# A change to a kernel

A Trainium2 kernel in Tile for eight cores. Each change is traced through the code before it is run; then its result is given, and at the end why.

## The inputs

From the reference program:

~~~python
kernel_name = 'mk_sandwich_d2_jaxref_r8_5852d9'
~~~

The reference program's inputs, by name, type and shape, before any split over the cores:

~~~text
L0_attn_x: bfloat16 [4, 512, 256]
L0_attn_Wq: bfloat16 [256, 2048]
L0_attn_Wk: bfloat16 [256, 2048]
L0_attn_Wv: bfloat16 [256, 2048]
L0_attn_Wo: bfloat16 [2048, 256]
L0_attn_betas: bfloat16 [1, 16, 1, 128]
L0_ffn_router_w: bfloat16 [8, 256]
L0_ffn_w_gate_up: bfloat16 [8, 256, 1024]
L0_ffn_w_down: bfloat16 [8, 512, 256]
L0_ffn_shared_gate_up: bfloat16 [256, 1024]
L0_ffn_shared_down: bfloat16 [512, 256]
L1_attn_Wq: bfloat16 [256, 256]
L1_attn_Wk: bfloat16 [256, 256]
L1_attn_Wv: bfloat16 [256, 256]
L1_attn_Wo: bfloat16 [256, 256]
L1_ffn_weight: bfloat16 [256, 256]
L1_ffn_scale_weight: bfloat16 [256]
L1_ffn_bias: bfloat16 [256]
~~~

## The kernel

This version passes the check below. Parts that the changes do not touch are left out, as marked.

~~~python
import contextlib
import ml_dtypes
import numpy as np
import concourse.bass as bass
import concourse.tile as tile
from concourse import mybir
F32 = mybir.dt.float32
BF16 = mybir.dt.bfloat16
F16 = mybir.dt.float16
ALU = mybir.AluOpType
ACTF = mybir.ActivationFunctionType
AX = mybir.AxisListType
PSUM = bass.MemoryType.PSUM
NH = 8
EPS = 1e-5
# ... lines 16 to 18 left out
    ab = ("core_a", "core_b")
    return {
        "L0_attn_x": (ab, None, None),
        "L0_attn_Wq": (None, "hbm"),
        "L0_attn_Wk": (None, "hbm"),
        "L0_attn_Wv": (None, "hbm"),
        "L0_attn_betas": (None, "hbm", None, None),
    }
def _consts():
    ident = np.eye(128, dtype=np.float32)
    p = np.arange(128)
    t = np.arange(64)
    mask = np.where(t[None, :] <= (p % 64)[:, None], 0.0, NEG).astype(np.float32)
    mask8 = np.tile(mask, (1, 8))
    ind = np.zeros((128, 4, 8), np.float32)
    for tt in range(4):
        for j in range(8):
            ind[:, tt, j] = ((tt * 128 + p) // 64 < j)
    cb = np.concatenate([ident, mask8, ind.reshape(128, 32)], axis=1).astype(ml_dtypes.bfloat16)
    tri = (p[:, None] < p[None, :]).astype(np.float32)
    base = np.tile(np.arange(512, dtype=np.float32)[None, :], (128, 1))
    ch = np.concatenate([ident, base, tri, np.ones((128, 128))], axis=1).astype(np.float16)
    return cb, ch
def kernel(tc: tile.TileContext, ins: dict, outs: list) -> None:
    nc = tc.nc
    out = outs[0]
    v, s, g, pe = nc.vector, nc.scalar, nc.gpsimd, nc.tensor
    cb_np, ch_np = _consts()
    cbd = nc.inline_tensor(cb_np)
    chd = nc.inline_tensor(ch_np)
    with tc.sbuf_pool(name="persist", bufs=1) as P, tc.sbuf_pool(name="small", bufs=4) as S, contextlib.ExitStack() as LATE, contextlib.ExitStack() as ATT:
        A = ATT.enter_context(tc.sbuf_pool(name="attn", bufs=1))
        W = ATT.enter_context(tc.sbuf_pool(name="work", bufs=2))
        x_sb = A.tile([128, 4, 256], BF16, name="x_sb")
        xsrc = ins["L0_attn_x"][0].rearrange("(t p) d -> p t d", p=128)
        nc.sync.dma_start(out=x_sb[:, 0:2, :], in_=xsrc[:, 0:2, :])
        nc.scalar.dma_start(out=x_sb[:, 2:4, :], in_=xsrc[:, 2:4, :])
        ch = P.tile([128, 128 + 512 + 256], F16, name="ch")
        nc.sync.dma_start(out=ch[:], in_=chd[:, :])
        cb = P.tile([128, 128 + 512 + 32], BF16, name="cb")
        ident16 = ch[:, 0:128]
        iota512 = ch[:, 128:640]
        tri16 = ch[:, 640:768]
        ones16 = ch[:, 768:896]
        identb = cb[:, 0:128]
        maskb = cb[:, 128:640]
        indb = cb[:, 640:672].rearrange("p (t j) -> p t j", t=4)
        def ldw(n, shape, src, pool=None, tag=None, bufs=None):
            kw = dict(tag=tag, bufs=bufs) if tag else {}
            w = (pool or P).tile(shape, BF16, name=n, **kw)
            nc.sync.dma_start(out=w[:], in_=src)
            return w
        pk2 = lambda a: a.rearrange("(p k) n -> p k n", k=2)
        big = dict(tag="w4k", bufs=7)
        wk = ldw("wk", [128, 2, 1024], pk2(ins["L0_attn_Wk"]), **big)
        nc.sync.dma_start(out=cb[:], in_=cbd[:, :])
        wq = ldw("wq", [128, 2, 1024], pk2(ins["L0_attn_Wq"]), **big)
        beta_bc = A.tile([128, 1024], BF16, name="beta_bc")
        bsrc = ins["L0_attn_betas"].rearrange("a h b d -> (a b) (h d)")
        nc.sync.dma_start(out=beta_bc[:], in_=bsrc.broadcast_to([128, 1024]))
        wv = ldw("wv", [128, 2, 1024], pk2(ins["L0_attn_Wv"]), **big)
        half = nc.sync.snap(nc.sync.partition_id() % 2)
        xres = P.tile([128, 2, 256], BF16, name="xres")
        xr = ins["L0_attn_x"][0].rearrange("(t j h r) d -> h t j r d", t=2, j=4, h=2, r=32)
        for t in range(2):
            nc.sync.dma_start(out=xres[:, t, :], in_=xr[bass.ds(half, 1), t].rearrange("a j r d -> (a j) r d"))
        wo = ldw("wo", [128, 16, 256], ins["L0_attn_Wo"].rearrange("(s p) n -> p s n", p=128))
        rw = ldw("rw", [8, 256], ins["L0_ffn_router_w"][:, :])
        sgu = ldw("sgu", [128, 2, 1024], pk2(ins["L0_ffn_shared_gate_up"]))
        sdn = ldw("sdn", [128, 4, 256], ins["L0_ffn_shared_down"].rearrange("(p c) n -> p c n", c=4))
        wgu, wdn = [], []
        def ldgu(e, pool=None, **kw):
            wgu.append(ldw(f"wgu{e}", [128, 2, 1024], pk2(ins["L0_ffn_w_gate_up"][e]), pool, **kw))
        def lddn(e, pool=None):
            wdn.append(ldw(f"wdn{e}", [128, 4, 256], ins["L0_ffn_w_down"][e].rearrange("(p c) n -> p c n", c=4), pool))
        l1w = []
        for i, n in enumerate(("L1_attn_Wk", "L1_attn_Wv", "L1_attn_Wq", "L1_attn_Wo", "L1_ffn_weight")):
            l1w.append(ldw(f"l1w{i}", [128, 2, 256], ins[n].rearrange("(k p) n -> p k n", p=128)))
        scw = P.tile([128, 2], BF16, name="scw")
        nc.sync.dma_start(out=scw[:], in_=ins["L1_ffn_scale_weight"].rearrange("(k p) -> p k", p=128), allow_slow_non_contiguous=True)
# ... lines 99 to 117 stand in the diff
            v.reciprocal(r[:], sd[:])
            return mv, r
# ... lines 120 to 127 stand in the diff
                c2 = S.tile([128, 1], F32, tag=f"cs{t}", name="cs")
                g.tensor_tensor(c2[:], csum[t][:], c[:], ALU.add)
                c = c2
            csum[t] = c
            if last:
                o = S.tile([128, 256], F32, tag="olast", name="olast")
                v.tensor_scalar(o[:], op, r[:], c[:], ALU.mult, ALU.subtract)
                v.tensor_tensor(xout, o[:], xin, ALU.add)
            else:
                v.scalar_tensor_tensor(xout, op, r[:], xin, ALU.mult, ALU.add)
        xnT = P.tile([128, 2, 512], F16, name="xnT")
        attT = P.tile([128, 8, NH, 64], BF16, name="attT")
        x1 = P.tile([128, 2, 256], F32, name="x1")
        xn2 = P.tile([128, 2, 256], F16, name="xn2")
        xn2T = P.tile([128, 2, 256], F16, name="xn2T")
        l1T = [P.tile([128, 2, 256], BF16, name=f"l1T{i}") for i in range(5)]
        rwT = P.tile([128, 2, 8], BF16, name="rwT")
        pgs = [P.tile([128, 512], F16, name=f"pg{t}") for t in range(2)]
        p1s = [P.tile([128, 512], F16, name=f"p1{t}") for t in range(2)]
        ohs = [P.tile([128, 8], F16, name=f"oh{t}") for t in range(2)]
        with (
# ... lines 149 to 160 stand in the diff
            s.activation(dummy[:], r[:], ACTF.Exp)
            qT = A.tile([128, NH, 512], BF16, name="qT")
            kT = A.tile([128, NH, 512], BF16, name="kT")
# ... lines 164 to 207 stand in the diff
                    for h in range(NH):
                        c0 = t * 64 + h * 8
                        pe.matmul(dp[:, c0 : c0 + 8], src[:, t, h, :], zb[:, h, :], start=True, stop=True, skip_group_check=True)
# ... lines 211 to 247 stand in the diff
                    nA[j] = A.tile([128, NH, 128], BF16, tag="nA", bufs=3, name="nA")
                for gg in range(2):
                    tiles = {j: PP.tile([128, 4, 128], F32, tag="pp", name="aps") for j in js}
                    for hh in range(4):
                        h = gg * 4 + hh
                        for j in js:
                            q0 = (j % 2) * 64
# ... lines 255 to 290 stand in the diff
                    for a in range(2):
                        c0 = t * 128 + a * 64
                        pe.matmul(sc[a * 64 : a * 64 + 64, h, :], qT[:, h, c0 : c0 + 64], kT[:, h, c0 : c0 + 64], start=False, stop=(h == NH - 1), skip_group_check=True)
                mx = S.tile([128, NH], F32, tag="mx", name="mx")
                v.tensor_reduce(mx[:], sc[:], AX.X, ALU.max)
                d = W.tile([128, NH, 64], F32, tag="d", bufs=1, name="d")
# ... lines 297 to 310 stand in the diff
                        pe.transpose(tp[q0 : q0 + 64, h, :], pn[q0 : q0 + 64, h, :], ident16[q0 : q0 + 64, q0 : q0 + 64])
                v.tensor_copy(pT[:, t], tp[:])
            def qnorm(t):
                for c in range(2):
                    bp = PP.tile([128, 4, 128], F32, tag="pp", name="bp")
# ... lines 316 to 347 stand in the diff
                v.tensor_copy(lg[:], lp[:])
                m8 = S.tile([128, 8], F32, tag="m8", name="m8")
                v.max(m8[:], lg[:])
                idx = S.tile([128, 8], mybir.dt.uint32, tag="idx", name="idx")
                v.max_index(idx[:], m8[:], lg[:])
                idf = S.tile([128, 1], F32, tag="idf", name="idf")
                v.tensor_copy(idf[:], idx[:, 0:1])
                oh = ohs[t]
                v.tensor_scalar(oh[:], iota512[:, 0:8], idf[:], None, ALU.is_equal)
                gt = S.tile([128, 1], F32, tag="gt", name="gt")
# ... lines 358 to 364 stand in the diff
                junk = S.tile([128, 8], F32, tag="junk", name="junk")
                rank = S.tile([128, 1], F32, tag="rank", name="rank")
                v.scalar_tensor_tensor(junk[:], rp[:], 1.0, oh[:], ALU.mult, ALU.mult, accum_out=rank[:])
                slot = S.tile([128, 1], F32, tag="slot", name="slot")
                v.scalar_tensor_tensor(slot[:], idf[:], 64.0, rank[:], ALU.mult, ALU.add)
# ... lines 370 to 421 stand in the diff
        xsT = P.tile([128, 2, 512], F16, name="xsT")
        sT = P.tile([128, 4, 2, 128], F16, name="sT")
        with (
            tc.tile_pool(name="p3", bufs=2, space=PSUM, reuse_waits="tile") as P3,
            tc.tile_pool(name="p3s", bufs=1, space=PSUM, reuse_waits="tile") as P3S,
        ):
            facc = [P3S.tile([128, 256], F32, name=f"facc{t}") for t in range(2)]
            for t in range(2):
                gp = P3.tile([128, 4, 128], F32, tag="gp", name="gps")
                up = P3.tile([128, 4, 128], F32, tag="up", name="ups")
                for c in range(4):
                    for ps, c0 in ((gp, 0), (up, 512)):
                        for k in range(2):
                            pe.matmul(ps[:, c, :], sgu[:, k, c0 + c : c0 + 512 : 4], xn2T[:, k, t * 128 : (t + 1) * 128], start=(k == 0), stop=(k == 1), skip_group_check=True)
                sg = W.tile([128, 512], BF16, tag="sg", name="sg")
                s.activation(sg[:], gp[:].rearrange("p c n -> p (c n)"), ACTF.Silu)
                hT = W.tile([128, 4, 128], BF16, tag="hT", name="hT")
                v.tensor_tensor(hT[:].rearrange("p c n -> p (c n)"), up[:].rearrange("p c n -> p (c n)"), sg[:], ALU.mult)
                for c in range(4):
                    pe.matmul(facc[t][:], hT[:, c, :], sdn[:, c, :], start=(c == 0), stop=False, skip_group_check=True)
            for k in range(2):
                xp = P3.tile([128, 512], F32, tag=("gp", "up")[k], name="xp")
                for t in range(2):
                    pe.matmul(xp[:], xn2[:, t, k::2], pgs[t][:], start=(t == 0), stop=(t == 1))
                (v.tensor_copy if k else s.copy)(xsT[:, k, :], xp[:])
            tp = P3S.tile([128, 4, 2, 128], F16, tag="tph", name="sTp")
            for i in range(4):
                for t in range(2):
                    pe.transpose(tp[:, i, t, :], p1s[t][:, i * 128 : (i + 1) * 128], ident16)
            v.tensor_copy(sT[:], tp[:])
            for i in range(4):
                gp = P3.tile([128, 512], F32, tag="gp", name="gp")
                up = P3.tile([128, 512], F32, tag="up", name="up")
                for ps, c in ((gp, 0), (up, 512)):
                    for k in range(2):
                        for a in range(2):
                            e = 2 * i + a
                            pe.matmul(ps[a * 64 : a * 64 + 64, :], xsT[:, k, e * 64 : e * 64 + 64], wgu[e][:, k, c : c + 512], start=(k == 0), stop=(k == 1), skip_group_check=True)
                sg = W.tile([128, 512], BF16, tag="sg", name="sg")
                s.activation(sg[:], gp[:], ACTF.Silu)
                hh = W.tile([128, 512], BF16, tag="hh", name="hh")
                v.tensor_tensor(hh[:], up[:], sg[:], ALU.mult)
                tp = P3S.tile([128, 4, 128], BF16, tag="tph", name="tph")
                for c in range(4):
                    pe.transpose(tp[:, c, :], hh[:, c::4], identb)
                hT = W.tile([128, 4, 128], BF16, tag="hT", name="hT")
                v.tensor_copy(hT[:], tp[:])
                op = P3S.tile([128, 256], F32, tag="oe", name="oe")
                for c in range(4):
                    for a in range(2):
                        pe.matmul(op[a * 64 : a * 64 + 64, :], hT[:, c, a * 64 : a * 64 + 64], wdn[2 * i + a][:, c, :], start=(c == 0), stop=(c == 3), skip_group_check=True)
                oe = W.tile([128, 256], BF16, tag="oeb", name="oeb")
                s.copy(oe[:], op[:])
                for t in range(2):
                    pe.matmul(facc[t][:], sT[:, i, t, :], oe[:], start=False, stop=(i == 3), skip_group_check=True)
            s.activation(dummy[:], sg[:, 0:1], ACTF.Sqrt, bias=epst[:], scale=0.0)
            for t in range(2):
                post_ln(facc[t][:], x1[:, t, :], x2[:, t, :], t)
        wkT, wvT, wqT, woT, wfT = l1T
        with tc.tile_pool(name="p4", bufs=1, space=PSUM, reuse_waits="tile") as P4:
            xn3 = W.tile([128, 2, 256], F16, name="xn3")
            xn3T = W.tile([128, 2, 256], F16, name="xn3T")
            def ln_T(src, dst, dstT):
                for t in range(2):
                    mv, r = stats([src[:, t, :]])
                    normalize(dst[:, t, :], src[:, t, :], mv, r, 0)
                    tp = P4.tile([128, 2, 128], F16, tag="tp", name="tp4")
                    for k in range(2):
                        pe.transpose(tp[:, k, :], dst[:, t, k * 128 : (k + 1) * 128], ident16)
                    v.tensor_copy(dstT[:, :, t * 128 : (t + 1) * 128], tp[:])
            ln_T(x2, xn3, xn3T)
            pr = []
            for i, w in enumerate((wkT, wvT, wqT)):
                ps = P4.tile([128, 2, 256], F32, name=f"l1p{i}")
                for m in range(2):
                    for k in range(2):
                        pe.matmul(ps[:, m, :], w[:, k, m * 128 : (m + 1) * 128], xn3T[:, k, :], start=(k == 0), stop=(k == 1), skip_group_check=True)
                pr.append(ps)
            ks = W.tile([128, 2, 256], F32, name="ks")
            kv = W.tile([128, 2, 256], F32, name="kv")
            ones = W.tile([128, 256], F32, name="ones")
            g.memset(ones[:], 1.0)
            cum = W.tile([128, 2, 256], F32, name="cum")
            for m in range(2):
                s.copy(ks[:, m, :], pr[0][:, m, :])
                v.tensor_tensor(kv[:, m, :], ks[:, m, :], pr[1][:, m, :], ALU.mult)
                v.tensor_tensor_scan(cum[:, m, :], ones[:], kv[:, m, :], 0.0, ALU.mult, ALU.add)
            mine = W.tile([128, 2, 8], F32, name="mine")
            v.tensor_copy(mine[:], cum[:].rearrange("p m (j r) -> p m j r", r=32)[:, :, :, 31])
            every = W.tile([128, 8, 16], F32, name="every")
            with tc.collective(replica_groups=[list(range(8))], shared_outs=[every[:]], sems=1) as cc:
                (recv,) = cc.sems
                inc = cc.remote_dma_broadcast_einops(every[:], mine[:].rearrange("p m j -> p (m j)"), remote_sem=recv, repeat="R p f -> S p R f")
# ... lines 515 to 518 left out
            off = W.tile([128, 2, 9], F32, name="off")
            g.memset(off[:], 0.0)
            v.tensor_copy(off[:, :, 1:9], every[:, bass.ds(peer, 1), :].rearrange("p a (m j) -> p (a m) j", m=2))
            tot = W.tile([128, 2, 256], F32, name="tot")
            for m in range(2):
                v.tensor_tensor(
                    tot[:, m, :].rearrange("p (j r) -> p j r", r=32),
                    cum[:, m, :].rearrange("p (j r) -> p j r", r=32),
                    off[:, m, bass.ds(vh, 8)].unsqueeze(2).broadcast_to([128, 8, 32]),
                    ALU.add,
                )
            vhat = W.tile([128, 2, 256], BF16, name="vhat")
            v.scalar_tensor_tensor(vhat[:], tot[:], 1.0 / 32, pr[2][:], ALU.mult, ALU.mult)
            for t in range(2):
# ... lines 533 to 535 left out
                post_ln(op[:], x2[:, t, :], x3[:, t, :], t)
            xn4 = W.tile([128, 2, 256], F16, name="xn4")
            xn4T = W.tile([128, 2, 256], F16, name="xn4T")
            ln_T(x3, xn4, xn4T)
            onesb = W.tile([1, 128], BF16, name="onesb")
            g.memset(onesb[:], 1.0)
            yalls = []
            for t in range(2):
# ... lines 544 to 547 left out
                y = W.tile([128, 256], BF16, name=f"y{t}")
                post_ln(op[:], x3[:, t, :], y[:], t, last=True)
                yalls.append(y)
            yall = [W.tile([128, 8, 256], BF16, name=f"yall{t}", bufs=1) for t in range(2)]
            orr = out.rearrange("b (t j h r) d -> t h b j r d", t=2, j=4, h=2, r=32)
            with tc.collective(replica_groups=[list(range(8))], shared_outs=[yall[0][:], yall[1][:]], sems=2) as cc:
                incs = [cc.remote_dma_broadcast_einops(yall[t][:], yalls[t][:], remote_sem=cc.sems[t], repeat="R p f -> S p R f") for t in range(2)]
# ... lines 555 to 559 left out
~~~

## The check

Each version is built for the chip and then run in the instruction-level simulator with its race detector on. The run must end, and the outputs must be finite and agree with the reference within bounds. A version can fail by a data race, a semaphore race, a deadlock, NaN or inf, wrong values, a read of memory that it has not written, or a refusal by the build. The simulator fills memory that was never written with NaN and refuses most reads of bytes that still belong to an earlier tile. Tile gives a tile its slot at its first write; tiles of one tag take their slots in the order in which the code first writes them, while other ready work may be reordered; a deadlock over slots is found when the kernel is built.

## Change 1, to the kernel above

~~~diff
--- before.py
+++ after.py
@@ -99,19 +99,27 @@
         bias1 = ldw("bias1", [1, 256], ins["L1_ffn_bias"].rearrange("(a n) -> a n", a=1))
         for e in range(4):
             ldgu(e, **big)
-            lddn(e)
+            if e < 3:
+                lddn(e)
         for e in range(4, 7):
             ldgu(e, **big)
         epst = P.tile([128, 1], F32, name="epst")
         v.memset(epst[:], EPS)
+        mhalf = P.tile([128, 1], F32, name="mhalf")
+        v.memset(mhalf[:], -0.5)
         dummy = P.tile([128, 1], F32, name="dummy")
-        def stats(srcs):
+        def stats(srcs, pool=False):
             n = len(srcs)
             mv = S.tile([128, n, 2], F32, tag="mv", name="mv")
             for i, a in enumerate(srcs):
                 st = S.tile([128, 6], F32, tag="st", name="st")
                 v.bn_stats(st[:], a)
                 v.bn_aggr(mv[:, i, :], st[:])
+            if pool:
+                r = S.tile([128, n], F32, tag="rs", name="rs")
+                g.tensor_scalar(r[:], mv[:, :, 1], 1.0, EPS, ALU.mult, ALU.add)
+                g.tensor_tensor(r[:], r[:], mhalf[:], ALU.pow)
+                return mv, r
             sd = S.tile([128, n], F32, tag="sd", name="sd")
             s.activation(sd[:], mv[:, :, 1], ACTF.Sqrt, bias=epst[:])
             r = S.tile([128, n], F32, tag="rs", name="rs")
@@ -120,8 +128,8 @@
         def normalize(dst, src, mv, r, i):
             v.tensor_scalar(dst, src, mv[:, i, 0:1], r[:, i : i + 1], ALU.subtract, ALU.mult)
         csum = [None, None]
-        def post_ln(op, xin, xout, t, last=False):
-            mv, r = stats([op])
+        def post_ln(op, xin, xout, t, last=False, pool=False):
+            mv, r = stats([op], pool)
             c = S.tile([128, 1], F32, tag=f"cs{t}", name="cs")
             g.tensor_tensor(c[:], mv[:, 0, 0:1], r[:], ALU.mult)
             if csum[t] is not None:
@@ -149,12 +157,14 @@
             tc.tile_pool(name="pp", bufs=4, space=PSUM) as PP,
             tc.tile_pool(name="pm", bufs=1, space=PSUM) as PM,
         ):
+            scf = P.tile([128, 2], F32, name="scf")
+            g.tensor_copy(scf[:], scw[:])
             s.activation(dummy[:], epst[:], ACTF.Sqrt)
             for t in range(4):
                 mv, r = stats([x_sb[:, t, :]])
                 xn = W.tile([128, 256], F16, tag="xn", bufs=2, name="xn")
                 normalize(xn[:], x_sb[:, t, :], mv, r, 0)
-                tp = PM.tile([128, 2, 128], F16, tag="tp", name="tp")
+                tp = PM.tile([128, 2, 128], F16, tag="tp", bufs=2, name="tp")
                 for k in range(2):
                     pe.transpose(tp[:, k, :], xn[:, k::2], ident16)
                 s.copy(xnT[:, :, t * 128 : (t + 1) * 128], tp[:])
@@ -164,44 +174,62 @@
             sk = A.tile([128, 4, NH, 128], BF16, name="sk")
             sqT = A.tile([128, 4, NH, 128], BF16, name="sqT")
             skT = A.tile([128, 4, NH, 128], BF16, name="skT")
+            vb = A.tile([128, 4, 1024], BF16, name="vb")
+            vd = A.tile([128, 4, 1024], BF16, name="vd")
             zb = A.tile([128, NH, 8], BF16, name="zb")
+            pT = A.tile([128, 4, NH, 64], F16, name="pT")
+            rk = A.tile([128, 4, NH], F32, name="rk")
+            nrk = A.tile([128, 4, NH], F32, name="nrk")
+            rqb = A.tile([128, 4, NH], BF16, name="rqb")
+            rq = A.tile([128, 4, NH], F32, name="rq")
+            obetab = A.tile([128, 1024], BF16, name="obetab")
+            betab = beta_bc
+            memp = [PM.tile([128, 4, 128], F32, name=f"memp{i}") for i in range(2)]
+            mems, nsk, nA = [None] * 8, [None] * 4, [None] * 8
             t4 = lambda a: a.rearrange("p (t n) -> p t n", t=4)
-            for h in range(NH):
+            def kproj(h):
                 ps = PP.tile([128, 512], F32, tag="pp", name="pk")
                 for k in range(2):
                     pe.matmul(ps[:], wk[:, k, h * 128 : (h + 1) * 128], xnT[:, k, :], start=(k == 0), stop=(k == 1))
-                e = W.tile([128, 512], BF16, tag="e", name="e")
+                e = W.tile([128, 512], BF16, tag="e", bufs=3, name="e")
                 s.activation(e[:], ps[:], ACTF.Exp)
+                e1 = W.tile([128, 512], BF16, tag="e1", name="e1")
                 if h % 4 == 3:
                     v.tensor_scalar(kT[:, h, :], ps[:], 1.0, None, ALU.add)
                 else:
                     s.activation(kT[:, h, :], ps[:], ACTF.Identity, bias=1.0)
-                e1 = W.tile([128, 512], BF16, tag="e1", name="e1")
                 v.tensor_scalar(e1[:], e[:], 1.0, None, ALU.min)
                 v.tensor_tensor(skT[:, :, h, :], t4(e1[:]), t4(kT[:, h, :]), ALU.max)
-                tp = PM.tile([128, 4, 128], BF16, tag="tp", name="tpk")
+            def ktrans(h):
+                tp = PM.tile([128, 4, 128], BF16, tag="tp", bufs=2, name="tpk")
                 for t in range(4):
                     pe.transpose(tp[:, t, :], skT[:, t, h, :], identb)
                 v.tensor_copy(sk[:, :, h, :], tp[:])
+            qe = [None] * NH
             def qproj(h):
                 ps = PP.tile([128, 512], F32, tag="pp", name="pq")
                 for k in range(2):
                     pe.matmul(ps[:], wq[:, k, h * 128 : (h + 1) * 128], xnT[:, k, :], start=(k == 0), stop=(k == 1))
-                s.copy(qT[:, h, :], ps[:])
-                e = W.tile([128, 512], BF16, tag="e", name="eq")
+                e = W.tile([128, 512], BF16, tag="e", bufs=3, name="eq")
                 s.activation(e[:], ps[:], ACTF.Exp)
-                q1 = W.tile([128, 512], BF16, tag="q1", name="q1")
+                if h % 2:
+                    s.copy(qT[:, h, :], ps[:])
+                else:
+                    v.tensor_copy(qT[:, h, :], ps[:])
+                q1 = W.tile([128, 512], BF16, tag="q1", bufs=3, name="q1")
                 g.tensor_scalar(q1[:], qT[:, h, :], 1.0, 1.0, ALU.mult, ALU.add)
+                qe[h] = (e, q1)
+            def qsig(h):
+                e, q1 = qe[h]
                 e1 = W.tile([128, 512], BF16, tag="e1", name="eq1")
                 v.tensor_scalar(e1[:], e[:], 1.0, None, ALU.min)
                 v.tensor_tensor(sqT[:, :, h, :], t4(q1[:]), t4(e1[:]), ALU.max)
-            qproj(0)
-            zp = PP.tile([128, NH, 8], F32, tag="pp", name="zp")
-            for h in range(NH):
-                for t in range(4):
-                    pe.matmul(zp[:, h, :], sk[:, t, h, :], indb[:, t, :], start=(t == 0), stop=(t == 3), skip_group_check=True)
-            v.tensor_scalar(zb[:], zp[:], 1.0 / 128, None, ALU.add)
-            qproj(1)
+            def zsums():
+                zp = PP.tile([128, NH, 8], F32, tag="pp", name="zp")
+                for h in range(NH):
+                    for t in range(4):
+                        pe.matmul(zp[:, h, :], sk[:, t, h, :], indb[:, t, :], start=(t == 0), stop=(t == 3), skip_group_check=True)
+                v.tensor_scalar(zb[:], zp[:], 1.0 / 128, None, ALU.add)
             def denominators(src, dst):
                 dp = PP.tile([128, 512], F32, tag="pp", name="dp")
                 for t in range(4):
@@ -211,37 +239,19 @@
                 for a in range(2):
                     w = dp[a * 64 : a * 64 + 64, a : a + 264].rearrange("p (t x) -> p t x", x=66)[:, :, 0:64]
                     v.reciprocal(dst[a * 64 : a * 64 + 64, :, :], w.rearrange("p t (h j) -> p t h j", j=8)[:, :, :, 0])
-            rk = A.tile([128, 4, NH], F32, name="rk")
-            denominators(skT, rk)
-            nrk = A.tile([128, 4, NH], F32, name="nrk")
-            v.tensor_scalar(nrk[:], rk[:], -1.0, None, ALU.mult)
-            nsk = [None] * 4
-            def mk_nsk(t):
+            def mk_nsk(t, eng):
                 nsk[t] = A.tile([128, NH, 128], BF16, tag="nsk", bufs=2, name="nsk")
-                (v if t == 1 else g).tensor_tensor(nsk[t][:], sk[:, t], nrk[:, t].unsqueeze(2).broadcast_to([128, NH, 128]), ALU.mult)
-            mk_nsk(0)
-            betab = beta_bc
-            obetab = A.tile([128, 1024], BF16, name="obetab")
-            s.activation(betab[:], beta_bc[:], ACTF.Tanh, scale=0.5)
-            g.tensor_scalar(obetab[:], betab[:], -0.5, 0.5, ALU.mult, ALU.add)
-            g.tensor_scalar(betab[:], betab[:], 0.5, 0.5, ALU.mult, ALU.add)
-            mk_nsk(1)
-            qproj(2)
-            qproj(3)
-            vb, vd = [None] * 4, [None] * 4
-            def vproj(t):
-                vb[t] = A.tile([128, 1024], BF16, tag="vb", bufs=3, name="vb")
-                vd[t] = A.tile([128, 1024], BF16, tag="vd", bufs=3, name="vd")
-                for c in range(2):
-                    cs = slice(c * 512, (c + 1) * 512)
-                    ps = PP.tile([128, 512], F32, tag="pp", name="pv")
-                    for k in range(2):
-                        pe.matmul(ps[:], xnT[:, k, t * 128 : (t + 1) * 128], wv[:, k, cs], start=(k == 0), stop=(k == 1))
-                    vv = W.tile([128, 512], BF16, tag="vv", bufs=3, name="vv")
-                    s.copy(vv[:], ps[:])
-                    v.tensor_tensor(vb[t][:, cs], vv[:], betab[:, cs], ALU.mult)
-                    g.tensor_tensor(vd[t][:, cs], vv[:], obetab[:, cs], ALU.mult)
-            nA = [None] * 8
+                eng.tensor_tensor(nsk[t][:], sk[:, t], nrk[:, t].unsqueeze(2).broadcast_to([128, NH, 128]), ALU.mult)
+            vvs = {}
+            def vproj(t, c):
+                cs = slice(c * 512, (c + 1) * 512)
+                ps = PP.tile([128, 512], F32, tag="pp", name="pv")
+                for k in range(2):
+                    pe.matmul(ps[:], xnT[:, k, t * 128 : (t + 1) * 128], wv[:, k, cs], start=(k == 0), stop=(k == 1))
+                vv = W.tile([128, 512], BF16, tag="vv", bufs=3, name="vv")
+                s.copy(vv[:], ps[:])
+                v.tensor_tensor(vb[:, t, cs], vv[:], betab[:, cs], ALU.mult)
+                g.tensor_tensor(vd[:, t, cs], vv[:], obetab[:, cs], ALU.mult)
             def mk_nA(t):
                 js = [j for j in (2 * t, 2 * t + 1) if 1 <= j <= 6]
                 for j in js:
@@ -255,36 +265,19 @@
                             pe.matmul(tiles[j][:, hh, :], sk[q0 : q0 + 64, t, h, :], nsk[t][q0 : q0 + 64, h, :], start=True, stop=True, skip_group_check=True)
                     for j in js:
                         s.copy(nA[j][:, gg * 4 : gg * 4 + 4, :], tiles[j][:])
-            memp = [PM.tile([128, 4, 128], F32, name=f"memp{i}") for i in range(2)]
-            mems = [None] * 8
-            def chain(j):
+            def chain_b(j):
                 t, q0 = j // 2, (j % 2) * 64
                 for h in range(NH):
-                    pe.matmul(memp[h // 4][:, h % 4, :], sk[q0 : q0 + 64, t, h, :], vb[t][q0 : q0 + 64, h * 128 : (h + 1) * 128], start=(j == 0 and h % 4 == 0), stop=False, skip_group_check=True)
+                    pe.matmul(memp[h // 4][:, h % 4, :], sk[q0 : q0 + 64, t, h, :], vb[q0 : q0 + 64, t, h * 128 : (h + 1) * 128], start=(j == 0 and h % 4 == 0), stop=False, skip_group_check=True)
+            def chain_a(j):
                 if j > 0:
                     for h in range(NH):
                         pe.matmul(memp[h // 4][:, h % 4, :], nA[j][:, h, :], mems[j][:, h, :], start=False, stop=False, skip_group_check=True)
                 mems[j + 1] = A.tile([128, NH, 128], BF16, tag="mem", bufs=4, name="mem")
                 s.copy(mems[j + 1][:, 0:4, :], memp[0][:])
                 v.tensor_copy(mems[j + 1][:, 4:8, :], memp[1][:])
-            vproj(0)
-            mk_nA(0)
-            qproj(4)
-            chain(0)
-            qproj(5)
-            vproj(1)
-            mk_nsk(2)
-            mk_nA(1)
-            qproj(6)
-            chain(1)
-            qproj(7)
-            rqb = A.tile([128, 4, NH], BF16, name="rqb")
-            rq = A.tile([128, 4, NH], F32, name="rq")
-            denominators(sqT, rq)
-            v.tensor_copy(rqb[:], rq[:])
-            pT = A.tile([128, 4, NH, 64], F16, name="pT")
-            rsl = []
-            def softmax(t):
+            sms = [None] * 4
+            def soft_a(t):
                 sc = PP.tile([128, NH, 64], F32, tag="pp", name="sc")
                 pe.matmul(sc[:].rearrange("p h n -> p (h n)"), identb, maskb, start=True, stop=False, skip_group_check=True)
                 for h in range(NH):
@@ -297,14 +290,19 @@
                 v.tensor_tensor(d[:], sc[:], mx[:].unsqueeze(2).broadcast_to([128, NH, 64]), ALU.subtract)
                 ex = W.tile([128, NH, 64], F32, tag="ex", bufs=1, name="ex")
                 s.activation(ex[:], d[:], ACTF.Exp, scale=QSCALE)
+                sms[t] = ex
+            def soft_b(t):
+                ex = sms[t]
                 sm = S.tile([128, NH], F32, tag="sm", name="sm")
                 v.tensor_reduce(sm[:], ex[:], AX.X, ALU.add)
                 rs = S.tile([128, NH], F32, tag="rsm", name="rsm")
                 v.reciprocal(rs[:], sm[:])
-                rsl[:] = [rs[:, 0:1]]
                 pn = W.tile([128, NH, 64], F16, tag="pn", name="pn")
                 g.tensor_tensor(pn[:], ex[:], rs[:].unsqueeze(2).broadcast_to([128, NH, 64]), ALU.mult)
-                tp = PM.tile([128, NH, 64], F16, tag="tp", name="tpp")
+                sms[t] = pn
+            def soft_c(t):
+                pn = sms[t]
+                tp = PM.tile([128, NH, 64], F16, tag="tp", bufs=2, name="tpp")
                 for h in range(NH):
                     for a in range(2):
                         q0 = a * 64
@@ -316,32 +314,34 @@
                     for i in range(4):
                         pe.matmul(bp[:, i, :], rqb[:, t, 4 * c + i : 4 * c + i + 1].broadcast_to([128, 128]), identb, start=True, stop=True, skip_group_check=True)
                     v.tensor_tensor(sqT[:, t, 4 * c : 4 * c + 4, :], sqT[:, t, 4 * c : 4 * c + 4, :], bp[:], ALU.mult)
-            def att(j):
+            aps = [None] * 8
+            def att_d(j):
                 t, q0 = j // 2, (j % 2) * 64
-                ap_ = PP.tile([128, NH, 64], F32, tag="pp", name="attp")
+                aps[j] = PP.tile([128, NH, 64], F32, tag="pp", name="attp")
                 for h in range(NH):
-                    pe.matmul(ap_[:, h, :], vd[t][q0 : q0 + 64, h * 128 : (h + 1) * 128], pT[q0 : q0 + 64, t, h, :], start=(h == 0), stop=(j == 0), skip_group_check=True)
+                    pe.matmul(aps[j][:, h, :], vd[q0 : q0 + 64, t, h * 128 : (h + 1) * 128], pT[q0 : q0 + 64, t, h, :], start=(h == 0), stop=(j == 0), skip_group_check=True)
+            def att_m(j):
+                t, q0 = j // 2, (j % 2) * 64
                 if j > 0:
                     for h in range(NH):
-                        pe.matmul(ap_[:, h, :], mems[j][:, h, :], sqT[:, t, h, q0 : q0 + 64], start=False, stop=True, skip_group_check=True)
-                s.copy(attT[:, j], ap_[:])
-            tp = PM.tile([128, 2, 8], BF16, tag="tp", name="tpr")
-            for k in range(2):
-                pe.transpose(tp[:, k, :], rw[:, k::2], identb[0:8, 0:8])
-            v.tensor_copy(rwT[:], tp[:])
-            def wo_ln(t):
-                op = PM.tile([128, 256], F32, tag="o", name="op")
+                        pe.matmul(aps[j][:, h, :], mems[j][:, h, :], sqT[:, t, h, q0 : q0 + 64], start=False, stop=True, skip_group_check=True)
+                s.copy(attT[:, j], aps[j][:])
+            def wo_mm(t):
+                op = PM.tile([128, 256], F32, tag="tp", bufs=2, name="op")
                 for sp in range(16):
                     pe.matmul(op[:], attT[:, t * 4 : t * 4 + 4, :, sp::16], wo[:, sp, :], start=(sp == 0), stop=(sp == 15))
-                post_ln(op[:], xres[:, t, :], x1[:, t, :], t)
-                mv, r = stats([x1[:, t, :]])
+                return op
+            def wo_ln(t, op, pool):
+                post_ln(op[:], xres[:, t, :], x1[:, t, :], t, pool=pool)
+                mv, r = stats([x1[:, t, :]], pool=pool)
                 normalize(xn2[:, t, :], x1[:, t, :], mv, r, 0)
-                tp = PM.tile([128, 2, 128], F16, tag="tp", name="tpx")
+                tp = PM.tile([128, 2, 128], F16, tag="tp", bufs=2, name="tpx")
                 for k in range(2):
                     pe.transpose(tp[:, k, :], xn2[:, t, k::2], ident16)
                 v.tensor_copy(xn2T[:, :, t * 128 : (t + 1) * 128], tp[:])
+                return r
             def router(t):
-                lp = PM.tile([128, 8], F32, tag="o", name="lp")
+                lp = PM.tile([128, 8], F32, tag="tp", bufs=2, name="lp")
                 for k in range(2):
                     pe.matmul(lp[:], xn2T[:, k, t * 128 : (t + 1) * 128], rwT[:, k, :], start=(k == 0), stop=(k == 1))
                 lg = S.tile([128, 8], F32, tag="lg", name="lg")
@@ -358,7 +358,7 @@
                 s.activation(gt[:], m8[:, 0:1], ACTF.Tanh, scale=0.5)
                 g2 = S.tile([128, 1], F32, tag="g2", name="g2")
                 g.tensor_scalar(g2[:], gt[:], 0.5, 0.5, ALU.mult, ALU.add)
-                rp = PM.tile([128, 8], F32, tag="o", name="rp")
+                rp = PM.tile([128, 8], F32, tag="tp", bufs=2, name="rp")
                 pe.matmul(rp[:], tri16, oh[:], start=True, stop=(t == 0))
                 if t == 1:
                     pe.matmul(rp[:], ones16, ohs[0][:], start=False, stop=True)
@@ -370,52 +370,102 @@
                 valid = S.tile([128, 1], F32, tag="valid", name="valid")
                 v.tensor_scalar(valid[:], rank[:], 64.0, None, ALU.is_lt)
                 v.tensor_scalar(p1s[t][:], iota512, slot[:], valid[:], ALU.is_equal, ALU.mult)
-                g.tensor_scalar(pgs[t][:], p1s[t][:], g2[:], 0.0, ALU.mult, ALU.add)
-            softmax(0)
-            qnorm(0)
-            att(0)
-            att(1)
-            vproj(2)
-            mk_nsk(3)
-            mk_nA(2)
-            softmax(1)
-            chain(2)
-            qnorm(1)
-            chain(3)
-            att(2)
-            att(3)
-            vproj(3)
-            mk_nA(3)
-            softmax(2)
-            chain(4)
-            softmax(3)
-            wo_ln(0)
-            qnorm(2)
-            chain(5)
-            att(4)
-            qnorm(3)
-            chain(6)
-            router(0)
-            att(5)
-            att(6)
-            att(7)
-            scf = S.tile([128, 2], F32, name="scf")
-            g.tensor_copy(scf[:], scw[:])
-            for k in range(2):
-                g.tensor_scalar(l1w[4][:, k, :], l1w[4][:, k, :], scf[:, k : k + 1], 0.0, ALU.mult, ALU.add)
-            wo_ln(1)
-            for i in range(5):
-                tp = PP.tile([128, 2, 256], BF16, tag="pp", name="tpw")
-                for k in range(2):
-                    for kk in range(2):
-                        pe.transpose(tp[:, kk, k * 128 : (k + 1) * 128], l1w[i][:, k, kk * 128 : (kk + 1) * 128], identb)
-                s.copy(l1T[i][:], tp[:])
-            router(1)
+                (v if t else g).tensor_scalar(pgs[t][:], p1s[t][:], g2[:], 0.0, ALU.mult, ALU.add)
+            with tc.manual_schedule():
+                kproj(0)
+                kproj(1)
+                for h in range(NH):
+                    if h + 2 < NH:
+                        kproj(h + 2)
+                    else:
+                        qproj(h + 2 - NH)
+                    ktrans(h)
+                s.activation(betab[:], beta_bc[:], ACTF.Tanh, scale=0.5)
+                g.tensor_scalar(obetab[:], betab[:], -0.5, 0.5, ALU.mult, ALU.add)
+                g.tensor_scalar(betab[:], betab[:], 0.5, 0.5, ALU.mult, ALU.add)
+                qproj(2)
+                zsums()
+                qsig(0)
+                qproj(3)
+                qsig(1)
+                denominators(skT, rk)
+                v.tensor_scalar(nrk[:], rk[:], -1.0, None, ALU.mult)
+                mk_nsk(0, g)
+                qproj(4)
+                qsig(2)
+                qsig(3)
+                vproj(0, 0)
+                mk_nsk(1, v)
+                qproj(5)
+                qsig(4)
+                vproj(0, 1)
+                qproj(6)
+                qsig(5)
+                chain_b(0)
+                mk_nA(0)
+                chain_a(0)
+                qproj(7)
+                qsig(6)
+                vproj(1, 0)
+                qsig(7)
+                soft_a(0)
+                denominators(sqT, rq)
+                v.tensor_copy(rqb[:], rq[:])
+                vproj(1, 1)
+                chain_b(1)
+                chain_a(1)
+                soft_b(0)
+                tp = PM.tile([128, 2, 8], BF16, tag="tp", bufs=2, name="tpr")
+                for k in range(2):
+                    pe.transpose(tp[:, k, :], rw[:, k::2], identb[0:8, 0:8])
+                v.tensor_copy(rwT[:], tp[:])
+                for t in range(4):
+                    if t < 3:
+                        mk_nA(t + 1)
+                        soft_a(t + 1)
+                    if t > 0:
+                        chain_b(2 * t)
+                        chain_a(2 * t)
+                    if t < 2:
+                        vproj(t + 2, 0)
+                    soft_c(t)
+                    if t < 2:
+                        vproj(t + 2, 1)
+                        mk_nsk(t + 2, g)
+                    qnorm(t)
+                    if 0 < t < 3:
+                        chain_b(2 * t + 1)
+                    att_d(2 * t)
+                    att_d(2 * t + 1)
+                    if 0 < t < 3:
+                        chain_a(2 * t + 1)
+                    att_m(2 * t)
+                    att_m(2 * t + 1)
+                    if t < 3:
+                        soft_b(t + 1)
+                    if t == 1:
+                        op0 = wo_mm(0)
+                    if t == 2:
+                        wo_ln(0, op0, True)
+                        router(0)
+                        for k in range(2):
+                            g.tensor_scalar(l1w[4][:, k, :], l1w[4][:, k, :], scf[:, k : k + 1], 0.0, ALU.mult, ALU.add)
+                        s.activation(dummy[:], sms[3][:, 0, 0:1], ACTF.Sqrt)
+                op1 = wo_mm(1)
+                r1 = wo_ln(1, op1, False)
+                s.activation(dummy[:], r1[:], ACTF.Silu)
+                for i in range(5):
+                    tp = PP.tile([128, 2, 256], BF16, tag="pp", name="tpw")
+                    for k in range(2):
+                        for kk in range(2):
+                            pe.transpose(tp[:, kk, k * 128 : (k + 1) * 128], l1w[i][:, k, kk * 128 : (kk + 1) * 128], identb)
+                    s.copy(l1T[i][:], tp[:])
+                router(1)
         ATT.close()
         P = LATE.enter_context(tc.sbuf_pool(name="late", bufs=1, reuse_waits="tile"))
         W = LATE.enter_context(tc.sbuf_pool(name="lwork", bufs=2, reuse_waits="tile"))
         ldgu(7, P)
-        for e in range(4, 8):
+        for e in range(3, 8):
             lddn(e, P)
         x2 = P.tile([128, 2, 256], F32, name="x2")
         x3 = P.tile([128, 2, 256], F32, name="x3")
~~~

### Trace

1. Diff by hunks.
- Loads: `lddn(3)` leaves the persistent pool; `mhalf` is added; `stats` gets a `pool` path on GpSimd.
- `post_ln` passes `pool` on.
- `scf` moves into `P` and is written early; PSUM tag "tp" gets `bufs=2`.
- Projections: `kproj`, `ktrans`, `qsig`, `zsums` become functions; "e" and "q1" get 3 slots; `vb`, `vd` become whole tiles of [128,4,1024].
- `mk_nsk` takes an engine; `vproj` takes a column half.
- `chain` splits into `chain_b`/`chain_a`, softmax into a/b/c, `att` into d/m, `wo_ln` into `wo_mm`/`wo_ln`.
- Tag "o" is folded into "tp"; `pgs` uses VectorE for t=1.
- The body is placed under `tc.manual_schedule()`.
- Late pool: `range(3, 8)` for `lddn`.

2. Weight lists. `wdn` receives 0,1,2 early and 3..7 late, so `wdn[2 * i + a]` still indexes by expert. `wgu` receives 0..6, then 7. Correct.

3. PSUM. PP has 4 slots of one bank. PM has "tp" × 2 plus `memp0` and `memp1`. The total is 8 banks, as before (1 tp + 1 o + 2 memp + 4). The largest "tp" tile is [128,256] F32, 1 KiB, within a bank. Fits.

4. SBUF, per partition, in bytes.
- Persistent: w4k 28672, wo 8192, attT 8192, wdn 6144, l1w 5120, l1T 5120, sgu 4096, pgs and p1s 4096, ch 1792, cb 1344, and sdn, xnT, x1, xn2, xn2T, xres, rw, bias1 about 10240. About 83000.
- `A`: five 8192 tiles 40960, vb and vd 16384, mem 8192, nA 6144, nsk 4096, pT 4096, x_sb, beta and obetab 6144, small 576. About 86600.
- `W`: xn 1024, e 3072, e1 2048, q1 3072, vv 3072, d 2048, ex 2048, pn 2048 = 18432.
- `S`: `olast` 4096 plus small tags, about 8000.

The sum is near 196000, against about 208 KiB (212992) usable by the Trainium skill's SBUF page. There are about 16 KiB to spare, so the growth fits.

5. New GpSimd arithmetic. `g.tensor_scalar(r[:], mv[:, :, 1], 1.0, EPS, ...)` gives var+eps, then `g.tensor_tensor(r[:], r[:], mhalf[:], ALU.pow)` raises it to -0.5. Shapes: the pool path is called with one source, so n=1 and `r` is [128,1], like `mhalf`. `mhalf` is written by `v.memset` before use. Both operands are SBUF; the Trainium skill's PSUM page bars GpSimd only from PSUM. Here `op` in PSUM is read by `v.bn_stats`, not by g. The base is positive, so there is no NaN. Whether GpSimd takes `pow` is something the Trainium skill does not say; it remains a small risk.

6. Other GpSimd operands, such as `scf`/`scw`, `qT`/`q1`, `vv`/`obetab`/`vd`, `sk`/`nrk`, `ex`/`rs`, `l1w[4]`, `p1s`: all SBUF. Legal.

7. "e" and "q1", 3 slots, held from `qproj` to `qsig`. The first loop's h=6 and h=7 issue `qproj(0)` and `qproj(1)`; `qproj(2)` makes live 0,1,2: three. After `qsig(0)`, `qproj(3)`: 1,2,3. After `qsig(1)`, `qproj(4)`: 2,3,4. After `qsig(2)` and `qsig(3)`, `qproj(5)`: 4,5. Then 5,6 and 6,7. Never four. kproj's "e" is consumed inside `kproj`.

8. Order of data. `zsums` follows `ktrans(7)`, so every `sk` exists. `denominators(skT, rk)` follows `zsums`, which writes `zb`. `denominators(sqT, rq)` follows `qsig(7)`. `soft_a(0)` follows `qproj(7)`. `qnorm(0)` follows `rqb`. `att_m` follows `qnorm(t)`. `vproj(2, .)` is at t=0 and `vproj(3, .)` at t=1, before `chain_b(4)` and `att_d(6)`. The Tanh into `betab` precedes both g rescales, and `obetab` reads before `betab` is rewritten. All hold.

9. Tag "tp" with 2 slots: `op0` is written at the end of t=1 and last read in `wo_ln(0)` at t=2. Between them only `soft_c(2)` takes a "tp" tile, in the other slot, released by `v.tensor_copy(pT[:, t], tp[:])`. `tpx` comes after `post_ln` has finished with `op`. `lp` and `rp` are consumed in turn. Two suffice.

10. Tag "mem", 4 slots. After `chain_a(0)` and `chain_a(1)`: mems 1,2. t=0: `att_m(1)` ends 1. t=1: 2,3,4 live until `att_m(2)` and `att_m(3)`. t=2: 4,5,6. t=3: 6,7. At most three.

11. Tag "nsk", 2 slots. `nsk[2]` is made at t=0 after `mk_nA(0)`, the last reader of `nsk[0]`; `nsk[3]` at t=1 after `mk_nA(1)`. `mk_nA(t + 1)` finds its nsk written each time.

12. Tag "nA", `bufs=3`. nA1 ends in `chain_a(1)` before the loop. t=0 writes nA2 and nA3. t=1 starts with `mk_nA(2)`, writing nA4 and nA5, before `chain_a(2)` reads nA2. Slots: nA4 takes nA1's, nA5 needs nA2's. Four are wanted and three exist. Does it lock, now that order is fixed?

13. Follow the engines. ScalarE stops at the gg=0 copy into nA5, waiting for TensorE's `chain_a(2)` to read nA2. TensorE must pass the gg=1 matmuls, `soft_a(2)`, `chain_b(2)` and `chain_a(2)`. PP slots: gg=0 holds a (j=4) and b (j=5); gg=1 takes c and d, free because `attp` of 0 and 1 were copied out earlier. `sc` then needs a slot: a is released by the gg=0 copy into nA4, which precedes the blocked copy. `chain_b(2)` needs `vb` of t=1, written earlier, and memp, whose last copies were in `chain_a(1)`. `chain_a(2)` needs mems[2] and nA2, both ready. So TensorE reaches it, nA2 is released and ScalarE goes on. No cycle with each engine in its own order. The passing order also wrote nA4 and nA5 (`mk_nA(2)`) before `chain(2)`. Only a builder holding one global order across engines would stop here; the printed lines do not settle that.

14. t=2: nA6 takes nA3's slot, whose reader `chain_a(3)` ran at t=1. Clear.

15. Tag "pp" elsewhere: `att_d(2t)` and `att_d(2t + 1)` hold two slots until `att_m`; only `chain_a` (memp) lies between. Clear.

16. Accumulation. `att_d` starts the bank at h==0 on its own tile; `att_m` adds. `memp` is started only by j=0 at h%4==0; `chain_b(2t+1)` comes after the copies of `chain_a(2t)`, so each snapshot is the same state as before. On TensorE, PSUM writes land in issue order, as the Trainium skill's PSUM page says. Values unchanged.

17. Slots of w4k: wgu4..6 wait on SP for wk, wq, wv; `scw`, `l1w` and `bias1` are traced before them, and nothing in the manual block reads wgu. `scf` therefore gets its data. No cycle.

18. Remaining: `sms[3]` at t=2 is `pn`, written by `soft_b(3)` just above; its values are nonnegative and the Sqrt result goes to `dummy` only. `r1` is still held when Silu reads it. `d` and `ex` with one slot each: `soft_b(t + 1)` ends before the next `soft_a`. `rsl` is removed with no printed reader left.

19. Weighing. No fault follows from the printed lines. The riskiest access is nA5's first write, closed by `sc` finding a released PP slot so that `chain_a(2)` runs. Residual doubts are the builder's treatment of that wait in a manual schedule, then `ALU.pow` on GpSimd. The forecast is a pass.

Verdict before the run: it passes the check (chance of passing: 70 in 100).

### Result

The version passed the check.

## Why change 1 passed

A near version deadlocked:

~~~text
concourse.bass_interp.DeadlockException: Deadlock detected!
Tile eq_418 (needed by I-419, InstActivation from kernel.py::214) is waiting for a slot of tag 'e' of pool 'work' (bufs=2); all of that tag's slots are held by eq_387, eq_401.
Tile wgu5_166 (needed by I-167, InstDMACopy from kernel.py::69) is waiting for a slot of tag 'w4k' of pool 'persist' (bufs=7); all of that tag's slots are held by wgu0_150, wgu1_154, wgu2_158, wgu3_162, wgu4_164, wq_117, wv_121.
If the tiles on a line above must be live at the same time, raise bufs= for their tag or give some of them another tag.
[cut]
~~~

From that version to this one:

~~~diff
--- before.py
+++ after.py
@@ -192,5 +192,5 @@
                 for k in range(2):
                     pe.matmul(ps[:], wk[:, k, h * 128 : (h + 1) * 128], xnT[:, k, :], start=(k == 0), stop=(k == 1))
-                e = W.tile([128, 512], BF16, tag="e", name="e")
+                e = W.tile([128, 512], BF16, tag="e", bufs=3, name="e")
                 s.activation(e[:], ps[:], ACTF.Exp)
                 e1 = W.tile([128, 512], BF16, tag="e1", name="e1")
@@ -211,5 +211,5 @@
                 for k in range(2):
                     pe.matmul(ps[:], wq[:, k, h * 128 : (h + 1) * 128], xnT[:, k, :], start=(k == 0), stop=(k == 1))
-                e = W.tile([128, 512], BF16, tag="e", name="eq")
+                e = W.tile([128, 512], BF16, tag="e", bufs=3, name="eq")
                 s.activation(e[:], ps[:], ACTF.Exp)
                 if h % 2:
@@ -217,5 +217,5 @@
                 else:
                     v.tensor_copy(qT[:, h, :], ps[:])
-                q1 = W.tile([128, 512], BF16, tag="q1", name="q1")
+                q1 = W.tile([128, 512], BF16, tag="q1", bufs=3, name="q1")
                 g.tensor_scalar(q1[:], qT[:, h, :], 1.0, 1.0, ALU.mult, ALU.add)
                 qe[h] = (e, q1)
~~~

The tightest place is tag "e". `qproj(0)`, `qproj(1)` and `qproj(2)` all write an "e" tile before `qsig(0)` reads the first, so three are live. `bufs=3` holds them. The later peak, `qproj(4)` after `qsig(1)`, is also three.

The near version had two slots for "e" and two for "q1"; the message names only "e". It shows `eq_418`, needed by an `InstActivation`, waiting on `eq_387` and `eq_401`. Only `qproj` names a tile `eq`. The ids lie 14 and then 17 apart, and the extra three match the three `betab` and `obetab` instructions before `qproj(2)`, so these are the tiles of `qproj(2)`, `qproj(0)` and `qproj(1)`.

The cycle is likely this. ScalarE's `s.activation(e[:], ps[:], ACTF.Exp)` waits for `qsig(0)` on VectorE. Under `manual_schedule`, `qsig(0)` follows `v.tensor_copy(qT[:, h, :], ps[:])` for h=2. That copy reads the same PSUM tile as the Exp. Tile keeps two engines off one bank at once, and the Trainium skill's PSUM page counts two reads as a collision, so the copy waits for the Exp.

The `w4k` line likely follows: `wq` and `wv` still have readers behind the stall.

Tag "nA" also wants a fourth tile early, but TensorE reaches `chain_a(2)` without the blocked ScalarE copy, so its slot comes free.

On a chip. No chip run of this version is shown, and a pass in the simulator leaves that open.

The trace in hindsight. The forecast was right. Step 7 decided it: its live sets 0,1,2 then 2,3,4 recount to three, the new `bufs`. It did not see why two slots would lock: likely the Exp and the VectorE copy sharing a PSUM tile. The sums of steps 3 and 4 recount: 8 banks, and near 196000 bytes, with the small tags estimated. The run settles two doubts for the checker: step 5's `ALU.pow` on GpSimd, and step 13's worry that a written-order hold would stop nA5. Step 13 left the builder's order open, and the pass bears out its per-engine reading.

To carry over. When a fixed schedule splits a producer from its consumer, count the tiles of each tag live at the peak. Where a tag is short, check whether the engine that frees the slot stands behind an instruction tied to the blocked writer, such as a second engine's read of the same PSUM tile.
